# A change to a kernel

A Trainium2 kernel in Tile for eight cores. Each change is traced through the code before it is run; then its result is given, and at the end why.

## The inputs

From the reference program:

~~~python
kernel_name = 'mk_adaln_d1_jaxref_r4_e501ff'
_drawn_inputs = setup_float32
def setup_float32(seed: int=0):
    np.random.seed(seed)
    _w = jnp.asarray
    def _L0_attn_setup():
        import jax, jax.numpy as jnp
        import numpy as np
        N_HEAD = 16
        key = jax.random.key(0)
        k1, k2, k3 = jax.random.split(key, 3)
        B, T, C = (4, 512, 512)
        x = jax.random.normal(k1, (B, T, C), dtype=jnp.float32)
        W_attn = jax.random.normal(k2, (3 * C, C), dtype=jnp.float32) * 0.02
        W_proj = jax.random.normal(k3, (C, C), dtype=jnp.float32) * 0.02
        return {'x': x, 'W_attn': W_attn, 'W_proj': W_proj}
    _L0_attn_in = _L0_attn_setup()
    def _L0_ffn_setup():
        import jax, jax.numpy as jnp
        import numpy as np
        B, P = (32, 64)
        DIMS = [512, 1024, 1024, 512]
        key = jax.random.key(0)
        ks = jax.random.split(key, 7)
        def lin(k, fan_out, fan_in):
            s = 1.0 / np.sqrt(fan_in)
            return jax.random.uniform(k, (fan_out, fan_in), jnp.float32, -s, s)
        return {'classifier_input': jax.random.normal(ks[0], (B, P, DIMS[0]), jnp.float32), 'W1': lin(ks[1], DIMS[1], DIMS[0]), 'b1': jax.random.uniform(ks[2], (DIMS[1],), jnp.float32, -0.02, 0.02), 'W2': lin(ks[3], DIMS[2], DIMS[1]), 'b2': jax.random.uniform(ks[4], (DIMS[2],), jnp.float32, -0.02, 0.02), 'W3': lin(ks[5], DIMS[3], DIMS[2]), 'b3': jax.random.uniform(ks[6], (DIMS[3],), jnp.float32, -0.02, 0.02)}
    _L0_ffn_in = _L0_ffn_setup()
    _L0_c = _w((lambda *s: np.random.randn(*s).astype(np.float32) * 0.05)(8, 512))
    _L0_wmod = _w((lambda *s: np.random.randn(*s).astype(np.float32) * 0.05)(512, 6 * 512) * 512 ** (-0.5))
    _d = {'L0_attn_x': _L0_attn_in['x'], 'L0_attn_W_attn': _L0_attn_in['W_attn'], 'L0_attn_W_proj': _L0_attn_in['W_proj'], 'L0_ffn_W1': _L0_ffn_in['W1'], 'L0_ffn_b1': _L0_ffn_in['b1'], 'L0_ffn_W2': _L0_ffn_in['W2'], 'L0_ffn_b2': _L0_ffn_in['b2'], 'L0_ffn_W3': _L0_ffn_in['W3'], 'L0_ffn_b3': _L0_ffn_in['b3'], 'L0_c': _L0_c, 'L0_wmod': _L0_wmod}
    _x0 = _d['L0_attn_x']
    _d['L0_attn_x'] = jax.random.normal(jax.random.fold_in(jax.random.key(0), 1), (8, 512, 512), dtype=_x0.dtype)
    del _x0
    return _d
def setup_float32(seed=0):
    import zlib
    import numpy as np
    out = dict(_drawn_inputs(seed))
    spreads = {}
    factors = {'L0_attn_W_attn': 8.0,
     'L0_attn_W_proj': 8.0,
     'L0_ffn_W1': 10.56,
     'L0_ffn_b1': 64.0,
     'L0_ffn_b2': 64.0,
     'L0_ffn_b3': 63.723,
     'L0_ffn_W2': 2.973}
    for name, (base, spread) in spreads.items():
        noise = np.random.default_rng([zlib.crc32(name.encode()), seed]).standard_normal(out[name].shape)
        drawn = base * np.exp(spread * noise) if base else spread * noise
        out[name] = jnp.asarray(drawn.astype(out[name].dtype))
    for name, factor in factors.items():
        out[name] = (out[name] * factor).astype(out[name].dtype)
    return out
def setup_inputs():
    return {k: jnp.asarray(v).astype(jnp.bfloat16) for k, v in setup_float32(0).items()}
~~~

## The kernel

This version passes the check below. Lines that stand in the diff are not repeated here, as marked.

~~~python
import concourse.bass as bass
import concourse.tile as tile
from concourse import mybir
from concourse.libnrt import PhysicalAddress, TRN2_NUM_CORES_PER_NODE
from concourse.replica_groups import (
    get_dma_mask_from_physical,
    logical_to_physical_core_id,
)
F32 = mybir.dt.float32
BF16 = mybir.dt.bfloat16
ALU = mybir.AluOpType
ACT = mybir.ActivationFunctionType
AX = mybir.AxisListType
ENG = mybir.EngineType
P = 128
# ... lines 16 to 26 stand in the diff
    phys0 = logical_to_physical_core_id(mine - rank, node)
    me = logical_to_physical_core_id(mine, node)
    target = PhysicalAddress.from_phys(phys0, node_id=node)
    mask = get_dma_mask_from_physical(me, phys0)
    return rank, target.pnc, target.rid, mask
def kernel(tc, ins, outs):
    nc = tc.nc
    x = ins["L0_attn_x"][0]
    c = ins["L0_c"]
    wat, wpr = ins["L0_attn_W_attn"], ins["L0_attn_W_proj"]
    w1, w2, w3 = ins["L0_ffn_W1"], ins["L0_ffn_W2"], ins["L0_ffn_W3"]
    b1, b2, b3 = ins["L0_ffn_b1"], ins["L0_ffn_b2"], ins["L0_ffn_b3"]
    wmod = ins["L0_wmod"]
    out = outs[0]
    V, S, G, T = nc.vector, nc.scalar, nc.gpsimd, nc.tensor
    from contextlib import ExitStack
# ... lines 43 to 68 stand in the diff
        nc.sync.dma_start(out=b_sb[16:20, :], in_=b3.rearrange("(k p) -> k p", p=P))
        nc.sync.dma_start(out=wm[:, :, 1024:3072], in_=wmr[:, :, 1024:3072])
        nc.sync.dma_start_transpose(out=wpT[:], in_=wpr[:, :])
        for f in range(2):
            nc.sync.dma_start_transpose(
                out=w1T[:, :, f * 512:(f + 1) * 512], in_=w1[f * 512:(f + 1) * 512, :])
        for f in range(4):
            nc.sync.dma_start_transpose(
                out=w2T[:, :, f * 256:(f + 1) * 256], in_=w2[f * 256:(f + 1) * 256, :])
        for f in range(2):
            nc.sync.dma_start_transpose(
                out=w3T[:, :, f * 256:(f + 1) * 256], in_=w3[f * 256:(f + 1) * 256, :])
        ident = cp.tile([P, P], BF16, name="ident")
# ... lines 82 to 87 stand in the diff
        V.memset(ones[:], 1.0)
        M = []
        for i in range(4):
# ... lines 91 to 116 stand in the diff
            for j in range(j0, j1):
                for k in range(4):
                    T.matmul(mp[:, j - j0, :], lhsT=wm[:, k, j * P:(j + 1) * P],
                             rhs=sc[:, :, k], start=(k == 0), stop=(k == 3))
            V.tensor_reduce(out=md[:, j0:j1], in_=mp[:], axis=AX.X, op=ALU.add)
        def layernorm(src, dst, w):
            n = len(src)
            st = wk.tile([P, n, 6], F32, name="st" + w)
            mv = wk.tile([P, n, 2], F32, name="mv" + w)
# ... lines 126 to 135 stand in the diff
        xn = cp.tile([P, 4, 512], BF16, name="xn")
        for i in (0, 2):
            layernorm([x_sb[:, i, :], x_sb[:, i + 1, :]], [xn[:, i, :], xn[:, i + 1, :]], "1")
        mod_cols(0, 8)
        V.tensor_scalar(out=md[:, 4:8], in0=md[:, 4:8], scalar1=1.0, scalar2=None, op0=ALU.add)
        h1T = cp.tile([P, 4, 512], BF16, name="h1T")
        for ct in range(4):
            tp = ps.tile([P, 512], BF16, name="tp", tag="s")
            for i in range(4):
                T.transpose(tp[:, i * P:(i + 1) * P], xn[:, i, ct * P:(ct + 1) * P], ident[:])
            if ct % 2:
                S.activation(h1T[:, ct, :], tp[:], ACT.Identity, bias=md[:, ct:ct + 1], scale=md[:, 4 + ct:5 + ct])
# ... lines 148 to 154 stand in the diff
        maskT = cp.tile([P, P], BF16, name="maskT")
        G.memset(maskT[:], 0.0)
        G.affine_select(out=maskT[:], in_=maskT[:], compare_op=ALU.is_ge, fill=-1e30,
                        base=0, pattern=[[1, P]], channel_multiplier=-1)
        sel4 = cp.tile([P, 4], BF16, name="sel4")
        G.memset(sel4[:], 0.0)
        for r in range(4):
            G.affine_select(out=sel4[:], in_=sel4[:], compare_op=ALU.not_equal, fill=-1.0,
                            base=-32 * r, pattern=[[-1, 4]], channel_multiplier=1)
        sel = cp.tile([P, 4, P], BF16, name="sel")
        G.tensor_copy(out=sel[:], in_=sel4[:, :, None].to_broadcast([P, 4, P]))
# ... lines 166 to 363 stand in the diff
                    total = 0
                    for r in range(1, 8):
                        src = logical_to_physical_core_id((arm.logical % TRN2_NUM_CORES_PER_NODE) + r, arm.pa.node_id)
                        me = logical_to_physical_core_id(arm.logical % TRN2_NUM_CORES_PER_NODE, arm.pa.node_id)
                        total += get_dma_mask_from_physical(src, me).bit_count()
# ... lines 369 to 374 stand in the diff
~~~

## The check

Each version is built for the chip and then run in the instruction-level simulator with its race detector on. The run must end, and the outputs must be finite and agree with the reference within bounds. A version can fail by a data race, a semaphore race, a deadlock, NaN or inf, wrong values, a read of memory that it has not written, or a refusal by the build. The simulator fills memory that was never written with NaN and refuses most reads of bytes that still belong to an earlier tile. Tile gives a tile its slot at its first write; tiles of one tag take their slots in the order in which the code first writes them, while other ready work may be reordered; a deadlock over slots is found when the kernel is built.

## Change 1, to the kernel above

~~~diff
--- before.py
+++ after.py
@@ -16,11 +16,71 @@
 BATCH = ("core_a", "core_b", "hbm")
 NG = {0: 4, 1: 2, 2: 1, 3: 1}
 SCALE = float(32.0 ** -0.5)
+SBANKS = 5
+ORDER = (3, 2, 1, 0)
+SPLIT = ((0, 1), (2, 3))
+LEAD = 90
+LOOK = (1, 1)
+TAIL = (-20, -20, -20, -20)
 def input_shard_spec():
     return {
         "L0_attn_x": (BATCH, None, None),
         "L0_c": (BATCH, None),
     }
+class Plan:
+    CROSS, SAME = 0.2, 0.1
+    def __init__(self, slots):
+        self.free = {k: [0.0] * n for k, n in slots.items()}
+        self.left, self.jobs, self.log = [], [], []
+    def add(self, name, prio, cost, run, deps=(), mode=None, take=(), give=(), after=0.0):
+        job = dict(name=name, prio=prio, cost=cost, run=run, deps=[d for d in deps if d], mode=mode,
+                   take=list(take), give=list(give), after=after, end=None, eng=None)
+        self.left.append(job)
+        return job
+    def start(self, job, eng, busy, mode):
+        t = max(busy[eng], job["after"])
+        for d in job["deps"]:
+            if d["end"] is None:
+                return None
+            lag = 0.0 if eng == d["eng"] == "PE" else self.SAME if eng == d["eng"] else self.CROSS
+            t = max(t, d["end"] + lag)
+        for pool in set(job["take"]):
+            n = job["take"].count(pool)
+            have = sorted(self.free[pool])
+            if len(have) < n:
+                return None
+            t = max(t, have[n - 1] + self.CROSS)
+        if eng == "PE" and job["mode"] != mode:
+            t = max(t, busy[eng] + 0.11)
+        return t
+    def trace(self):
+        busy, mode = {"PE": 0.0, "ACT": 0.0, "DVE": 0.0, "POOL": 0.0}, None
+        while self.left:
+            ready = []
+            for job in self.left:
+                best = None
+                for eng, cost in job["cost"].items():
+                    t = self.start(job, eng, busy, mode)
+                    if t is not None and (best is None or t + cost < best[0] + job["cost"][best[1]]):
+                        best = (t, eng)
+                if best:
+                    ready.append((best[0], best[1], job))
+            t0, eng, _ = min(ready, key=lambda r: (r[0], r[2]["prio"]))
+            t, eng, job = min((r for r in ready if r[1] == eng and r[0] <= t0 + 0.15),
+                              key=lambda r: (r[2]["prio"], r[0]))
+            self.left.remove(job)
+            for pool in job["take"]:
+                self.free[pool].sort()
+                self.free[pool].pop(0)
+            if eng == "PE":
+                mode = job["mode"]
+            job["eng"], job["end"] = eng, t + job["cost"][eng]
+            busy[eng] = job["end"]
+            for pool in job["give"]:
+                self.free[pool].append(job["end"])
+            self.log.append((t, job["end"], eng, job["name"]))
+            job["run"](eng)
+        return max(busy.values())
 def rank0_route(arm):
     node, rank = arm.pa.node_id, arm.logical % 8
     mine = arm.logical % TRN2_NUM_CORES_PER_NODE
@@ -43,26 +103,25 @@
     with ExitStack() as ctx:
         cp = ctx.enter_context(tc.sbuf_pool(name="const", bufs=1))
         wk = ctx.enter_context(tc.sbuf_pool(name="work", bufs=2))
-        ps = ctx.enter_context(tc.psum_pool(name="ps", bufs=5))
-        po = ctx.enter_context(tc.psum_pool(name="po", bufs=1))
-        pg = ctx.enter_context(tc.psum_pool(name="pg", bufs=2))
+        ps = ctx.enter_context(tc.psum_pool(name="ps", bufs=SBANKS))
+        pg = ctx.enter_context(tc.psum_pool(name="pg", bufs=8 - SBANKS))
         S.preload_act_table_set("natural_log_exp_and_others")
-        c_sb = cp.tile([4, P], BF16, name="c_sb")
-        nc.sync.dma_start(out=c_sb[:], in_=c[0, :].rearrange("(k p) -> k p", p=P))
         x_sb = cp.tile([P, 4, 512], BF16, name="x_sb")
+        c_sb = cp.tile([P, 4], BF16, name="c_sb")
+        S.dma_start(out=c_sb[:], in_=c[0, :].rearrange("(k p) -> p k", p=P))
         for i in range(4):
             nc.sync.dma_start(out=x_sb[:, i, :], in_=x[i * P:(i + 1) * P, :])
         wm = cp.tile([P, 4, 3072], BF16, name="wm")
         wmr = wmod.rearrange("(k p) j -> p k j", p=P)
-        nc.sync.dma_start(out=wm[:, :, 0:1024], in_=wmr[:, :, 0:1024])
+        for j in (0, 512):
+            nc.sync.dma_start(out=wm[:, :, j:j + 512], in_=wmr[:, :, j:j + 512])
         waT = cp.tile([P, 4, 1536], BF16, name="waT")
         wpT = cp.tile([P, 4, 512], BF16, name="wpT")
         w1T = cp.tile([P, 4, 1024], BF16, name="w1T")
         w2T = cp.tile([P, 8, 1024], BF16, name="w2T")
         w3T = cp.tile([P, 8, 512], BF16, name="w3T")
-        for f in range(3):
-            nc.sync.dma_start_transpose(
-                out=waT[:, :, f * 512:(f + 1) * 512], in_=wat[f * 512:(f + 1) * 512, :])
+        for f0, f1 in ((0, 256), (512, 768), (1024, 1536), (256, 512), (768, 1024)):
+            nc.sync.dma_start_transpose(out=waT[:, :, f0:f1], in_=wat[f0:f1, :])
         b_sb = cp.tile([20, P], BF16, name="b_sb")
         nc.sync.dma_start(out=b_sb[0:8, :], in_=b1.rearrange("(k p) -> k p", p=P))
         nc.sync.dma_start(out=b_sb[8:16, :], in_=b2.rearrange("(k p) -> k p", p=P))
@@ -82,6 +141,15 @@
         G.memset(ident[:], 0.0)
         G.affine_select(out=ident[:], in_=ident[:], compare_op=ALU.not_equal, fill=1.0,
                         base=0, pattern=[[-1, P]], channel_multiplier=1)
+        zero = cp.tile([P, 512], BF16, name="zero")
+        V.memset(zero[:], 0.0)
+        warm = ps.tile([P, 512], F32, name="warm", tag="s")
+        for k in range(20):
+            T.matmul(warm[:], lhsT=zero[:, 0:P], rhs=zero[:], start=True, stop=True)
+        eps = cp.tile([P, 1], F32, name="eps")
+        V.memset(eps[:], 1e-5)
+        one = cp.tile([P, 1], F32, name="one")
+        V.memset(one[:], 1.0)
         mhalf = cp.tile([P, 4], F32, name="mhalf")
         G.memset(mhalf[:], -0.5)
         ones = cp.tile([P, P], BF16, name="ones")
@@ -91,26 +159,19 @@
             m = cp.tile([P, P], BF16, name=f"M{i}")
             V.memset(m[:], 0.0)
             M.append(m)
-        cc2 = wk.tile([4, 2, P], F32, name="cc2")
-        V.tensor_scalar(out=cc2[:, 0, :], in0=c_sb[:], scalar1=0.0, scalar2=None, op0=ALU.min)
-        V.tensor_scalar(out=cc2[:, 1, :], in0=c_sb[:], scalar1=0.0, scalar2=-2.0, op0=ALU.max, op1=ALU.mult)
-        V.tensor_tensor(out=cc2[:, 1, :], in0=cc2[:, 1, :], in1=c_sb[:], op=ALU.add)
-        ce = wk.tile([4, 2, P], F32, name="ce")
-        S.activation(ce[:], cc2[:], ACT.Exp)
-        th = wk.tile([4, P], F32, name="th")
-        V.tensor_scalar(out=th[:], in0=ce[:, 1, :], scalar1=1.0, scalar2=None, op0=ALU.add)
-        V.reciprocal(out=th[:], in_=th[:])
-        V.tensor_tensor(out=th[:], in0=th[:], in1=ce[:, 0, :], op=ALU.mult)
+        ca = wk.tile([P, 4], F32, name="ca")
+        S.activation(ca[:], c_sb[:], ACT.Abs)
+        S.activation(ca[:], ca[:], ACT.Exp, scale=-1.0)
+        S.activation(ca[:], ca[:], ACT.Ln, bias=one[:])
+        th = wk.tile([P, 4], F32, name="th")
+        V.scalar_tensor_tensor(out=th[:], in0=c_sb[:], scalar=0.0, in1=ca[:], op0=ALU.min, op1=ALU.subtract)
+        S.activation(th[:], th[:], ACT.Exp)
         V.tensor_tensor(out=th[:], in0=th[:], in1=c_sb[:], op=ALU.mult)
-        scp = pg.tile([P, 3, 4], BF16, name="scp", tag="g")
+        sc = cp.tile([P, 3, 4], BF16, name="sc")
         for q in range(3):
-            part = wk.tile([4, P], BF16, name="part", bufs=3)
-            V.tensor_copy(out=part[:], in_=th[:])
-            T.transpose(scp[:, q, :], part[:], ident[0:4, 0:4])
+            V.tensor_copy(out=sc[:, q, :], in_=th[:])
             if q < 2:
-                V.tensor_tensor(out=th[:], in0=th[:], in1=part[:], op=ALU.subtract)
-        sc = cp.tile([P, 3, 4], BF16, name="sc")
-        V.tensor_copy(out=sc[:], in_=scp[:])
+                V.tensor_tensor(out=th[:], in0=th[:], in1=sc[:, q, :], op=ALU.subtract)
         md = cp.tile([P, 24], F32, name="md")
         def mod_cols(j0, j1):
             mp = pg.tile([P, j1 - j0, 3], F32, name="mp", tag="g")
@@ -126,10 +187,9 @@
             for k in range(n):
                 V.bn_stats(out=st[:, k, :], in_=src[k])
                 V.bn_aggr(out=mv[:, k, :], in_=st[:, k, :])
-            ve = wk.tile([P, n], F32, name="ve" + w)
-            V.tensor_scalar(out=ve[:], in0=mv[:, :, 1], scalar1=1e-5, scalar2=None, op0=ALU.add)
             rs = wk.tile([P, n], F32, name="rs" + w)
-            G.tensor_tensor(out=rs[:], in0=ve[:], in1=mhalf[:, 0:n], op=ALU.pow)
+            S.activation(rs[:], mv[:, :, 1], ACT.Ln, bias=eps[:])
+            S.activation(rs[:], rs[:], ACT.Exp, scale=-0.5)
             for k in range(n):
                 V.tensor_scalar(out=dst[k], in0=src[k], scalar1=mv[:, k, 0:1], scalar2=rs[:, k:k + 1],
                                 op0=ALU.subtract, op1=ALU.mult)
@@ -148,7 +208,7 @@
             else:
                 V.tensor_scalar(out=h1T[:, ct, :], in0=tp[:], scalar1=md[:, 4 + ct:5 + ct],
                                 scalar2=md[:, ct:ct + 1], op0=ALU.mult, op1=ALU.add)
-        maskn = cp.tile([P, P], F32, name="maskn")
+        maskn = cp.tile([P, P], BF16, name="maskn")
         G.memset(maskn[:], 0.0)
         G.affine_select(out=maskn[:], in_=maskn[:], compare_op=ALU.is_ge, fill=-1e30,
                         base=0, pattern=[[-1, P]], channel_multiplier=1)
@@ -166,198 +226,288 @@
         QT = cp.tile([P, 4, 512], BF16, name="QT")
         KT = cp.tile([P, 4, 512], BF16, name="KT")
         vsb = cp.tile([P, 4, 512], BF16, name="vsb")
-        def qk(g):
-            for ft, dst in ((g, QT), (4 + g, KT)):
-                qp = pg.tile([P, 512], F32, name="qp", tag="g")
+        plan = Plan({"s": SBANKS, "g": 8 - SBANKS})
+        add = plan.add
+        def cols(n):
+            return n / 1950.0
+        def copy(dst, src):
+            def run(eng):
+                if eng == "ACT":
+                    S.activation(dst, src[0], ACT.Copy)
+                else:
+                    V.tensor_copy(out=dst, in_=src[0])
+            return run
+        EVAC = {"ACT": 0.5, "DVE": 0.62}
+        def qk(g, prio):
+            out = []
+            for ft, dst, after in ((g, QT, 2.7 * (g > 1)), (4 + g, KT, 3.9 * (g > 1))):
+                qp = []
+                def mm(eng, ft=ft, qp=qp):
+                    qp.append(pg.tile([P, 512], F32, name="qp", tag="g")[:])
+                    for ct in range(4):
+                        T.matmul(qp[0], lhsT=waT[:, ct, ft * P:(ft + 1) * P], rhs=h1T[:, ct, :],
+                                 start=(ct == 0), stop=(ct == 3))
+                m = add(f"qk{ft}", prio, {"PE": cols(2048)}, mm, take="g", after=after)
+                out.append(add(f"qke{ft}", prio, EVAC, copy(dst[:, g, :], qp), [m], give="g"))
+            return out
+        def vproj(i, prio):
+            vp = []
+            def mm(eng):
+                vp.append(pg.tile([P, 512], F32, name="vp", tag="g")[:])
                 for ct in range(4):
-                    T.matmul(qp[:], lhsT=waT[:, ct, ft * P:(ft + 1) * P], rhs=h1T[:, ct, :],
+                    T.matmul(vp[0], lhsT=h1T[:, ct, i * P:(i + 1) * P], rhs=waT[:, ct, 1024:1536],
                              start=(ct == 0), stop=(ct == 3))
-                S.activation(dst[:, g, :], qp[:], ACT.Copy)
-        def vproj(i):
-            vp = pg.tile([P, 512], F32, name="vp", tag="g")
-            for ct in range(4):
-                T.matmul(vp[:], lhsT=h1T[:, ct, i * P:(i + 1) * P], rhs=waT[:, ct, 1024:1536],
-                         start=(ct == 0), stop=(ct == 3))
-            S.activation(vsb[:, i, :], vp[:], ACT.Copy)
+            m = add(f"v{i}", prio, {"PE": cols(2048)}, mm, take="g", after=1.5)
+            return add(f"ve{i}", prio, EVAC, copy(vsb[:, i, :], vp), [m], give="g")
         gb_sb = cp.tile([P, 3, 512], BF16, name="gb_sb")
-        wpS = cp.tile([P, 4, 512], BF16, name="wpS")
-        w3S = cp.tile([P, 8, 512], BF16, name="w3S")
-        w1S = cp.tile([P, 4, 1024], BF16, name="w1S")
         bT = cp.tile([P, 20], F32, name="bT")
         b1T = cp.tile([P, 8], F32, name="b1T")
-        def fold_gates():
-            bp = pg.tile([P, 20], BF16, name="bp", tag="g")
-            T.transpose(bp[:], b_sb[:], ident[0:20, 0:20])
-            V.tensor_copy(out=bT[:], in_=bp[:])
-            mod_cols(8, 24)
-            V.tensor_scalar(out=md[:, 16:20], in0=md[:, 16:20], scalar1=1.0, scalar2=None, op0=ALU.add)
-            gate = cp.tile([P, 12], F32, name="gate")
-            for o, j in ((0, 8), (4, 20)):
-                ab = wk.tile([P, 4], F32, name="ab")
-                V.tensor_scalar(out=ab[:], in0=md[:, j:j + 4], scalar1=-1.0, scalar2=0.25, op0=ALU.mult, op1=ALU.max)
-                V.tensor_tensor(out=ab[:], in0=ab[:], in1=md[:, j:j + 4], op=ALU.max)
-                sg = wk.tile([P, 4], F32, name="sg")
-                V.tensor_scalar(out=sg[:], in0=md[:, j:j + 4], scalar1=0.0, scalar2=2.0, op0=ALU.is_ge, op1=ALU.mult)
-                V.scalar_tensor_tensor(out=gate[:, o:o + 4], in0=sg[:], scalar=-1.0, in1=ab[:], op0=ALU.add, op1=ALU.mult)
-            V.tensor_tensor(out=gate[:, 8:12], in0=gate[:, 4:8], in1=bT[:, 16:20], op=ALU.mult)
+        gate = cp.tile([P, 12], F32, name="gate")
+        def folds(prio):
+            reduced = []
+            for half in (0, 1):
+                j0, mp = 8 + 8 * half, []
+                def mm(eng, j0=j0, mp=mp):
+                    mp.append(pg.tile([P, 8, 3], F32, name="mp", tag="g"))
+                    for j in range(8):
+                        for k in range(4):
+                            T.matmul(mp[0][:, j, :], lhsT=wm[:, k, (j0 + j) * P:(j0 + j + 1) * P],
+                                     rhs=sc[:, :, k], start=(k == 0), stop=(k == 3))
+                def red(eng, j0=j0, mp=mp):
+                    V.tensor_reduce(out=md[:, j0:j0 + 8], in_=mp[0][:], axis=AX.X, op=ALU.add)
+                m = add(f"mod{half}", prio, {"PE": 0.9}, mm, take="g", after=11.4)
+                reduced.append(add(f"modr{half}", prio, {"DVE": 0.1}, red, [m], give="g"))
+            bp = []
+            def biasT(eng):
+                bp.append(pg.tile([P, 20], BF16, name="bp", tag="g"))
+                T.transpose(bp[0][:], b_sb[:], ident[0:20, 0:20])
+            bt = add("bt", prio, {"PE": 0.05}, biasT, take="g", after=5.5)
+            bt = add("btc", prio, {"DVE": 0.1}, lambda eng: V.tensor_copy(out=bT[:], in_=bp[0][:]), [bt], give="g")
+            def gates(eng):
+                md2 = md[:, 8:24].rearrange("p (a b) -> p a b", b=4)[:, 0:4:3, :]
+                ab = wk.tile([P, 2, 4], F32, name="ab")
+                sg = wk.tile([P, 2, 4], F32, name="sg")
+                V.tensor_scalar(out=ab[:], in0=md2, scalar1=-1.0, scalar2=0.25, op0=ALU.mult, op1=ALU.max)
+                V.tensor_scalar(out=sg[:], in0=md2, scalar1=0.0, scalar2=2.0, op0=ALU.is_ge, op1=ALU.mult)
+                V.tensor_tensor(out=ab[:], in0=ab[:], in1=md2, op=ALU.max)
+                V.tensor_scalar(out=md[:, 16:20], in0=md[:, 16:20], scalar1=1.0, scalar2=None, op0=ALU.add)
+                V.scalar_tensor_tensor(out=gate[:, 0:8].rearrange("p (a b) -> p a b", b=4), in0=sg[:], scalar=-1.0,
+                                       in1=ab[:], op0=ALU.add, op1=ALU.mult)
+                V.tensor_tensor(out=gate[:, 8:12], in0=gate[:, 4:8], in1=bT[:, 16:20], op=ALU.mult)
+            gt = add("gates", prio, {"DVE": 0.85}, gates, reduced + [bt])
+            rows = []
             for q in range(3):
-                gp = pg.tile([P, 512], F32, name="gp", tag="g")
-                for ct in range(4):
-                    dg = wk.tile([P, P], BF16, name="dg", bufs=4)
-                    G.tensor_scalar(out=dg[:], in0=ident[:], scalar1=gate[:, q * 4 + ct:q * 4 + ct + 1], scalar2=None, op0=ALU.mult)
-                    T.matmul(gp[:, ct * P:(ct + 1) * P], lhsT=ones[:], rhs=dg[:], start=True, stop=True)
-                S.activation(gb_sb[:, q, :], gp[:], ACT.Copy)
-                if q == 0:
-                    G.tensor_tensor(out=wpS[:], in0=wpT[:], in1=gb_sb[:, 0:1, :].to_broadcast([P, 4, 512]), op=ALU.mult)
-        def fold_w1():
-            for ct in range(4):
-                V.tensor_scalar(out=w1S[:, ct, :], in0=w1T[:, ct, :], scalar1=md[:, 16 + ct:17 + ct], scalar2=None, op0=ALU.mult)
-            sbr = wk.tile([P, 4], BF16, name="sbr")
-            V.tensor_copy(out=sbr[:], in_=md[:, 12:16])
-            b1p = pg.tile([P, 8], F32, name="b1p", tag="g")
-            for ft in range(8):
-                for ct in range(4):
-                    T.matmul(b1p[:, ft:ft + 1], lhsT=w1T[:, ct, ft * P:(ft + 1) * P], rhs=sbr[:, ct:ct + 1],
-                             start=(ct == 0), stop=(ct == 3))
-            V.tensor_tensor(out=b1T[:], in0=b1p[:], in1=bT[:, 0:8], op=ALU.add)
-        def fold_w3():
-            for hh in range(2):
-                G.tensor_tensor(out=w3S[:, hh * 4:hh * 4 + 4, :], in0=w3T[:, hh * 4:hh * 4 + 4, :],
-                                in1=gb_sb[:, 1:2, :].to_broadcast([P, 4, 512]), op=ALU.mult)
+                dgs, gp = [], []
+                def diag(eng, q=q, dgs=dgs):
+                    for ct in range(4):
+                        dg = wk.tile([P, P], BF16, name="dg", bufs=12)
+                        V.tensor_scalar(out=dg[:], in0=ident[:], scalar1=gate[:, q * 4 + ct:q * 4 + ct + 1],
+                                        scalar2=None, op0=ALU.mult)
+                        dgs.append(dg)
+                def spread(eng, dgs=dgs, gp=gp):
+                    gp.append(pg.tile([P, 512], F32, name="gp", tag="g")[:])
+                    for ct in range(4):
+                        T.matmul(gp[0][:, ct * P:(ct + 1) * P], lhsT=ones[:], rhs=dgs[ct][:], start=True, stop=True)
+                d = add(f"diag{q}", prio + q, {"DVE": 0.65}, diag, [gt])
+                m = add(f"gp{q}", prio + q, {"PE": cols(512)}, spread, [d], take="g")
+                rows.append(add(f"gpe{q}", prio + q, EVAC, copy(gb_sb[:, q, :], gp), [m], give="g"))
+            wps = [add(f"wp{c}", prio + 1, {"DVE": 0.35}, lambda eng, c=c: V.tensor_tensor(
+                out=wpT[:, c, :], in0=wpT[:, c, :], in1=gb_sb[:, 0, :], op=ALU.mult), [rows[0]], after=13.5)
+                for c in range(4)]
+            b1p, sbr = [], wk.tile([P, 4], BF16, name="sbr")
+            def b1mm(eng):
+                b1p.append(pg.tile([P, 8], F32, name="b1p", tag="g"))
+                for ft in range(8):
+                    for ct in range(4):
+                        T.matmul(b1p[0][:, ft:ft + 1], lhsT=w1T[:, ct, ft * P:(ft + 1) * P], rhs=sbr[:, ct:ct + 1],
+                                 start=(ct == 0), stop=(ct == 3))
+            sb = add("sbr", prio + 1, {"DVE": 0.08}, lambda eng: V.tensor_copy(out=sbr[:], in_=md[:, 12:16]), reduced)
+            m = add("b1mm", prio + 2, {"PE": 0.9}, b1mm, [sb], take="g", after=17.5)
+            b1 = add("b1", prio + 2, {"DVE": 0.1}, lambda eng: V.tensor_tensor(
+                out=b1T[:], in0=b1p[0][:], in1=bT[:, 0:8], op=ALU.add), [m, bt], give="g")
+            w1s = [add(f"w1{c}", prio + 3, {"DVE": 0.41}, lambda eng, c=c: V.tensor_scalar(
+                out=w1T[:, c, :], in0=w1T[:, c, :], scalar1=md[:, 16 + c:17 + c], scalar2=None, op0=ALU.mult),
+                [gt, m]) for c in range(4)]
+            w3s = [add(f"w3{c}", prio + 3, {"POOL": 2.05}, lambda eng, c=c: G.tensor_tensor(
+                out=w3T[:, 2 * c:2 * c + 2, :], in0=w3T[:, 2 * c:2 * c + 2, :],
+                in1=gb_sb[:, 1:2, :].to_broadcast([P, 2, 512]), op=ALU.mult), [rows[1]], after=31.0) for c in range(4)]
+            return wps, rows, w1s + [b1], w3s
         aT = [cp.tile([P, 4, P], BF16, name=f"aT{i}") for i in range(4)]
-        def att_scores(i, g0):
-            ng = NG[i]
-            tiles = [ps.tile([P, ng, (i + 1) * P], F32, name="sq", tag="s") for r in range(4)]
-            for gi in range(ng):
+        st_jobs = []
+        def attention(i, g0, prio, qkdeps, vdeps):
+            ng, n = NG[i], i + 1
+            w = ng * n * P
+            name = f"{i}{g0}"
+            sq, mp, mT, sk, PT = {}, [], [], [], []
+            def scores(rs):
+                def run(eng):
+                    for r in rs:
+                        sq[r] = ps.tile([P, ng, n * P], F32, name="sq", tag="s")
+                    for r in rs:
+                        T.matmul(sq[r][:, :, i * P:n * P], lhsT=ident[:], rhs=maskn[:, None, :].to_broadcast([P, ng, P]),
+                                 start=True, stop=False, skip_group_check=True)
+                    for gi in range(ng):
+                        for r in rs:
+                            pr = slice(32 * r, 32 * r + 32)
+                            T.matmul(sq[r][:, gi, :], lhsT=QT[pr, g0 + gi, i * P:n * P], rhs=KT[pr, g0 + gi, 0:n * P],
+                                     start=False, stop=(gi == ng - 1), skip_group_check=True)
+                return run
+            mx = []
+            for rs, look in zip(SPLIT, LOOK):
+                before = st_jobs[-look] if len(st_jobs) >= look else None
+                m = add(f"S{name}.{rs[0]}", prio - LEAD, {"PE": len(rs) * cols(ng * P) + cols(w) + 0.11}, scores(rs), qkdeps + [before],
+                        mode=32, take="s" * len(rs))
+                for r in rs:
+                    mx.append(add(f"mx{name}.{r}", prio - LEAD, {"DVE": w / 960.0 + 0.065}, lambda eng, r=r: V.tensor_reduce(
+                        out=M[i][:, 32 * r + g0:32 * r + g0 + ng], in_=sq[r][:], axis=AX.X, op=ALU.max), [m], give="s"))
+            def maxT(eng):
+                mp.append(ps.tile([P, P], BF16, name="mtp", tag="s"))
+                T.transpose(mp[0][:], M[i][:], ident[:])
+            def maxcopy(eng):
+                mT.append(wk.tile([P, P], BF16, name="mT", bufs=3))
+                V.tensor_copy(out=mT[0][:], in_=mp[0][:])
+            m = add(f"mtp{name}", prio, {"PE": 0.07}, maxT, mx, take="s")
+            mt = add(f"mT{name}", prio - 1, {"DVE": 0.14}, maxcopy, [m], give="s")
+            def probs(eng):
                 for r in range(4):
-                    pr = slice(32 * r, 32 * r + 32)
-                    T.matmul(tiles[r][:, gi, :], lhsT=QT[pr, g0 + gi, i * P:(i + 1) * P],
-                             rhs=KT[pr, g0 + gi, 0:(i + 1) * P], start=True, stop=True)
-            for r in range(4):
-                dgb = tiles[r][:, :, i * P:(i + 1) * P]
-                V.tensor_tensor(out=dgb, in0=dgb, in1=maskn[:, None, :].to_broadcast([P, ng, P]), op=ALU.add)
-                V.tensor_reduce(out=M[i][:, 32 * r + g0:32 * r + g0 + ng], in_=tiles[r][:], axis=AX.X, op=ALU.max)
-            mp = ps.tile([P, P], BF16, name="mtp", tag="s")
-            T.transpose(mp[:], M[i][:], ident[:])
-            mT = wk.tile([P, P], BF16, name="mT", bufs=3)
-            V.tensor_copy(out=mT[:], in_=mp[:])
-            return mT
-        def att_probs(i, g0, mT):
-            ng, n = NG[i], i + 1
-            tiles = [ps.tile([P, ng, n, P], F32, name="sk", tag="s") for r in range(4)]
-            for r in range(4):
-                T.matmul(tiles[r][:, :, i, :], lhsT=ident[:], rhs=maskT[:, None, :].to_broadcast([P, ng, P]),
-                         start=True, stop=False, skip_group_check=True)
-            for gi in range(ng):
-                for j in range(n):
+                    sk.append(ps.tile([P, ng, n, P], F32, name="sk", tag="s"))
+                for r in range(4):
+                    T.matmul(sk[r][:, :, i, :], lhsT=ident[:], rhs=maskT[:, None, :].to_broadcast([P, ng, P]),
+                             start=True, stop=False, skip_group_check=True)
+                for gi in range(ng):
+                    for j in range(n):
+                        for r in range(4):
+                            pr = slice(32 * r, 32 * r + 32)
+                            T.matmul(sk[r][:, gi, j, :], lhsT=KT[pr, g0 + gi, j * P:(j + 1) * P],
+                                     rhs=QT[pr, g0 + gi, i * P:n * P], start=False, stop=False, skip_group_check=True)
+                for gi in range(ng):
                     for r in range(4):
                         pr = slice(32 * r, 32 * r + 32)
-                        T.matmul(tiles[r][:, gi, j, :], lhsT=KT[pr, g0 + gi, j * P:(j + 1) * P],
-                                 rhs=QT[pr, g0 + gi, i * P:(i + 1) * P],
-                                 start=False, stop=False, skip_group_check=True)
-            for gi in range(ng):
-                for r in range(4):
-                    pr = slice(32 * r, 32 * r + 32)
-                    T.matmul(tiles[r][:, gi, :, :], lhsT=sel[pr, g0 + gi, :],
-                             rhs=mT[pr, None, :].to_broadcast([32, n, P]),
-                             start=False, stop=(gi == ng - 1), skip_group_check=True)
-            PT = wk.tile([P, 4, ng, n, P], BF16, name="PT", bufs=3)
-            for r in range(4):
-                S.activation(PT[:, r], tiles[r][:], ACT.Exp, scale=SCALE)
-            return PT
-        def att_out(i, g0, PT):
-            ng, n = NG[i], i + 1
+                        T.matmul(sk[r][:, gi, :, :], lhsT=sel[pr, g0 + gi, :], rhs=mT[0][pr, None, :].to_broadcast([32, n, P]),
+                                 start=False, stop=(gi == ng - 1), skip_group_check=True)
+                PT.append(wk.tile([P, 4, ng, n, P], BF16, name="PT", bufs=3))
+            m = add(f"ST{name}", prio, {"PE": 4 * cols(ng * P) + 2 * cols(w) + 0.15}, probs, [mt], mode=32, take="ssss")
+            st_jobs.append(m)
+            ex = [add(f"ex{name}.{r}", prio, {"ACT": w / 1200.0 + 0.06}, lambda eng, r=r: S.activation(
+                PT[0][:, r], sk[r][:], ACT.Exp, scale=SCALE), [m], give="s") for r in range(4)]
             nsub = min(ng, 2)
+            done = []
             for s0 in range(0, ng, nsub):
-                av = po.tile([P, 2, nsub, P], F32, name="av", tag="o")
-                for kind in (1, 0):
-                    for gi in range(nsub):
-                        for j in range(n):
-                            for r in range(4):
-                                h = (g0 + s0 + gi) * 4 + r
-                                lhsT = ones[:, 0:32] if kind else vsb[:, j, h * 32:(h + 1) * 32]
-                                T.matmul(av[32 * r:32 * r + 32, kind, gi, :], lhsT=lhsT,
-                                         rhs=PT[:, r, s0 + gi, j, :], start=(j == 0), stop=(j == n - 1))
-                rec = wk.tile([P, nsub, P], F32, name="rec")
-                S.activation(rec[:], av[:, 1], ACT.Ln)
-                S.activation(rec[:], rec[:], ACT.Exp, scale=-1.0)
-                V.tensor_tensor(out=aT[i][:, g0 + s0:g0 + s0 + nsub, :], in0=av[:, 0], in1=rec[:], op=ALU.mult)
-        x1b = [None] * 4
-        xt = [None] * 4
+                av, rec = [], []
+                def outs(eng, s0=s0, av=av):
+                    av.append(pg.tile([P, 2, nsub, P], F32, name="av", tag="g"))
+                    for kind in (1, 0):
+                        for gi in range(nsub):
+                            for j in range(n):
+                                for r in range(4):
+                                    h = (g0 + s0 + gi) * 4 + r
+                                    lhsT = ones[:, 0:32] if kind else vsb[:, j, h * 32:(h + 1) * 32]
+                                    T.matmul(av[0][32 * r:32 * r + 32, kind, gi, :], lhsT=lhsT,
+                                             rhs=PT[0][:, r, s0 + gi, j, :], start=(j == 0), stop=(j == n - 1))
+                def logden(eng, av=av, rec=rec):
+                    rec.append(wk.tile([P, nsub, P], F32, name="rec", bufs=3))
+                    S.activation(rec[0][:], av[0][:, 1], ACT.Ln)
+                m = add(f"AV{name}.{s0}", prio, {"PE": 2 * nsub * n * (cols(P) + 0.004) + 0.05}, outs, ex + vdeps, mode="col", take="g")
+                ln = add(f"ln{name}", prio - 1, {"ACT": 0.06 + nsub * 0.107}, logden, [m])
+                er = add(f"er{name}", prio - 1, {"ACT": 0.1 + nsub * 0.107}, lambda eng, rec=rec: S.activation(
+                    rec[0][:], rec[0][:], ACT.Exp, scale=-1.0), [ln])
+                done.append(add(f"mu{name}", prio, {"DVE": 0.07 + nsub * 0.134}, lambda eng, s0=s0, av=av, rec=rec: V.tensor_tensor(
+                    out=aT[i][:, g0 + s0:g0 + s0 + nsub, :], in0=av[0][:, 0], in1=rec[0][:], op=ALU.mult), [er], give="g"))
+            return done
         res = cp.tile([P, 4, 512], BF16, name="res")
-        land = cp.tile([P, 8, 4, 512], BF16, name="land")
-        def post(i):
-            yp = pg.tile([P, 512], F32, name="yp", tag="g")
-            for ct in range(4):
-                T.matmul(yp[:], lhsT=aT[i][:, ct, :], rhs=wpS[:, ct, :], start=(ct == 0), stop=(ct == 3))
-            x1 = wk.tile([P, 512], BF16, name="x1")
-            V.tensor_tensor(out=x1[:], in0=yp[:], in1=x_sb[:, i, :], op=ALU.add)
+        land = cp.tile([P, 7, 4, 512], BF16, name="land")
+        def ffn(i, prio, heads, wps, rows, w1s, w3s):
+            yp, tp2, op = [], [], []
+            x1 = cp.tile([P, 512], BF16, name=f"x1{i}")
             xb = cp.tile([P, 512], F32, name=f"x1b{i}")
-            G.tensor_tensor(out=xb[:], in0=x1[:], in1=gb_sb[:, 2, :], op=ALU.add)
-            x1b[i] = xb
-            xn2 = wk.tile([P, 512], BF16, name="xn2")
-            layernorm([x1[:]], [xn2[:]], "2")
-            tp2 = pg.tile([P, 4, P], BF16, name="tp2", tag="g")
-            for ct in range(4):
-                T.transpose(tp2[:, ct, :], xn2[:, ct * P:(ct + 1) * P], ident[:])
-            h2 = wk.tile([P, 4, P], BF16, name="h2")
-            S.activation(h2[:], tp2[:], ACT.Copy)
-            xt[i] = h2
-        def relu(k, dst, src, bias):
-            if k % 2:
-                V.tensor_scalar(out=dst, in0=src, scalar1=bias, scalar2=0.0, op0=ALU.add, op1=ALU.max)
-            else:
-                S.activation(dst, src, ACT.Relu, bias=bias)
-        def ffn(i):
-            g1 = wk.tile([P, 8, P], BF16, name="g1")
-            g2 = wk.tile([P, 8, P], BF16, name="g2")
-            def part(w, nk, src, dst, bt, b0, f0):
-                fp = pg.tile([P, 4, P], F32, name="fp", tag="g")
-                for f in range(4):
-                    for ct in range(nk):
-                        T.matmul(fp[:, f, :], lhsT=w[:, ct, (f0 + f) * P:(f0 + f + 1) * P], rhs=src[:, ct, :],
-                                 start=(ct == 0), stop=(ct == nk - 1))
-                for f in range(4):
-                    relu(f, dst[:, f0 + f, :], fp[:, f, :], bt[:, b0 + f0 + f:b0 + f0 + f + 1])
-            def last():
-                op = pg.tile([P, 512], F32, name="op", tag="g")
-                for ct in range(8):
-                    T.matmul(op[:], lhsT=g2[:, ct, :], rhs=w3S[:, ct, :], start=(ct == 0), stop=(ct == 7))
-                V.tensor_tensor(out=res[:, i, :], in0=op[:], in1=x1b[i][:], op=ALU.add)
-            return [lambda f0=f0: part(w1S, 4, xt[i], g1, b1T, 0, f0) for f0 in (0, 4)] + \
-                   [lambda f0=f0: part(w2T, 8, g1, g2, bT, 8, f0) for f0 in (0, 4)] + [last]
-        steps = [(i, g0) for i in (3, 2, 1, 0) for g0 in range(0, 4, NG[i])]
-        todo = {0: [lambda: qk(1), fold_gates], 1: [lambda: qk(2)], 2: [lambda: qk(3), fold_w1], 3: [fold_w3]}
-        qk(0)
-        mts = {steps[0]: att_scores(*steps[0])}
-        for i in range(4):
-            vproj(i)
-        pend = []
-        for n, st in enumerate(steps):
-            for job in todo.get(n, []):
-                job()
-            PT = att_probs(*st, mts[st])
-            if n + 1 < len(steps):
-                mts[steps[n + 1]] = att_scores(*steps[n + 1])
-            att_out(*st, PT)
-            if st[1] + NG[st[0]] == 4:
-                post(st[0])
-                pend.append((st[0], ffn(st[0])))
-            left = len([s for s in steps if s[0] == st[0] and s[1] > st[1]])
-            for i, parts in pend:
-                if i != st[0]:
-                    k = -(-len(parts) // (left + 1))
-                    for _ in range(k):
-                        parts.pop(0)()
-        for i, parts in pend:
-            for pt in parts:
-                pt()
+            st = wk.tile([P, 6], F32, name="st2", bufs=4)
+            mv = wk.tile([P, 2], F32, name="mv2", bufs=4)
+            ve = wk.tile([P, 1], F32, name="ve2", bufs=4)
+            rs = wk.tile([P, 1], F32, name="rs2", bufs=4)
+            xn2 = wk.tile([P, 512], BF16, name="xn2", bufs=4)
+            h2 = wk.tile([P, 4, P], BF16, name="h2", bufs=4)
+            g1 = wk.tile([P, 8, P], BF16, name="g1", bufs=4)
+            g2 = wk.tile([P, 8, P], BF16, name="g2", bufs=4)
+            def proj(eng):
+                yp.append(pg.tile([P, 512], F32, name="yp", tag="g")[:])
+                for ct in range(4):
+                    T.matmul(yp[0], lhsT=aT[i][:, ct, :], rhs=wpT[:, ct, :], start=(ct == 0), stop=(ct == 3))
+            def stats(eng):
+                V.bn_stats(out=st[:], in_=x1[:])
+                V.bn_aggr(out=mv[:], in_=st[:])
+                V.tensor_scalar(out=ve[:], in0=mv[:, 1:2], scalar1=1e-5, scalar2=None, op0=ALU.add)
+            def flip(eng):
+                tp2.append(pg.tile([P, 4, P], BF16, name="tp2", tag="g")[:])
+                for ct in range(4):
+                    T.transpose(tp2[0][:, ct, :], xn2[:, ct * P:(ct + 1) * P], ident[:])
+            m = add(f"pj{i}", prio, {"PE": cols(2048)}, proj, heads + wps, take="g")
+            m = add(f"x1{i}", prio, {"DVE": 0.62}, lambda eng: V.tensor_tensor(
+                out=x1[:], in0=yp[0], in1=x_sb[:, i, :], op=ALU.add), [m], give="g")
+            bs = add(f"bs{i}", prio, {"DVE": 1.0}, stats, [m])
+            pw = add(f"pw{i}", prio, {"POOL": 0.6}, lambda eng: G.tensor_tensor(
+                out=rs[:], in0=ve[:], in1=mhalf[:, 0:1], op=ALU.pow), [bs])
+            xbj = add(f"xb{i}", prio + 5, {"POOL": 1.15}, lambda eng: G.tensor_tensor(
+                out=xb[:], in0=x1[:], in1=gb_sb[:, 2, :], op=ALU.add), [m, rows[2], pw])
+            m = add(f"xn{i}", prio, {"DVE": 0.34}, lambda eng: V.tensor_scalar(
+                out=xn2[:], in0=x1[:], scalar1=mv[:, 0:1], scalar2=rs[:], op0=ALU.subtract, op1=ALU.mult), [pw])
+            m = add(f"tp{i}", prio, {"PE": cols(512)}, flip, [m], take="g")
+            ins_ = [add(f"h2{i}", prio, EVAC, copy(h2[:], tp2), [m], give="g")] + w1s
+            for l, (w, nk, src, dst, bt, b0, after) in enumerate(((w1T, 4, h2, g1, b1T, 0, 0.0), (w2T, 8, g1, g2, bT, 8, 25.6))):
+                outs_ = []
+                for f0 in (0, 4):
+                    fp = []
+                    ms = []
+                    for f in range(4):
+                        def mm(eng, f=f, f0=f0, fp=fp, w=w, nk=nk, src=src):
+                            if not fp:
+                                fp.append(pg.tile([P, 4, P], F32, name="fp", tag="g"))
+                            for ct in range(nk):
+                                T.matmul(fp[0][:, f, :], lhsT=w[:, ct, (f0 + f) * P:(f0 + f + 1) * P], rhs=src[:, ct, :],
+                                         start=(ct == 0), stop=(ct == nk - 1))
+                        ms.append(add(f"f{l + 1}{i}.{f0 + f}", prio + 1 + l + f0 / 10 - f / 100, {"PE": nk * cols(P)}, mm, ins_ + ms[-1:],
+                                      take="" if ms else "g", after=after))
+                    def relus(eng, f0=f0, fp=fp, dst=dst, bt=bt, b0=b0):
+                        for f in range(4):
+                            d, sr = dst[:, f0 + f, :], fp[0][:, f, :]
+                            bias = bt[:, b0 + f0 + f:b0 + f0 + f + 1]
+                            if eng == "DVE":
+                                V.tensor_scalar(out=d, in0=sr, scalar1=bias, scalar2=0.0, op0=ALU.add, op1=ALU.max)
+                            else:
+                                S.activation(d, sr, ACT.Relu, bias=bias)
+                    outs_.append(add(f"r{l + 1}{i}.{f0}", prio + 1 + l + f0 / 10, {"DVE": 0.82, "ACT": 1.02}, relus, ms, give="g"))
+                ins_ = outs_
+            ms = []
+            for c in range(0, 8, 2):
+                def mm(eng, c=c):
+                    if not c:
+                        op.append(pg.tile([P, 512], F32, name="op", tag="g")[:])
+                    for ct in (c, c + 1):
+                        T.matmul(op[0], lhsT=g2[:, ct, :], rhs=w3T[:, ct, :], start=(ct == 0), stop=(ct == 7))
+                ms.append(add(f"f3{i}.{c}", prio + 3, {"PE": cols(1024)}, mm, ins_ + w3s + ms[-1:], take="" if ms else "g"))
+            return add(f"res{i}", prio + 3, {"DVE": 0.62}, lambda eng: V.tensor_tensor(
+                out=res[:, i, :], in0=op[0], in1=xb[:], op=ALU.add), [ms[-1], xbj], give="g")
+        qks, vs = {}, []
+        for g in range(4):
+            qks[g] = qk(g, 100 * g - 30)
+            if g == 0:
+                vs = [vproj(i, 50) for i in range(4)]
+        wps, rows, w1s, w3s = folds(260)
+        prio = 100
+        for k, i in enumerate(ORDER):
+            heads = []
+            for g0 in range(0, 4, NG[i]):
+                deps = [d for g in range(g0, g0 + NG[i]) for d in qks[g]]
+                heads += attention(i, g0, prio, deps, vs)
+                prio += 100
+            ffn(i, prio + TAIL[k], heads, wps, rows, w1s, w3s)
+        with tc.manual_schedule(engines={ENG.PE, ENG.Activation, ENG.DVE}):
+            PLAN_END = plan.trace()
         with tc.collective(replica_groups=[list(range(8))], shared_outs=[land[:]], sems=4) as cc:
             for arm in tc.SwitchCoreId([ENG.Pool, ENG.SP]):
                 rank, pnc, rid, mask = rank0_route(arm)
                 if rank:
                     for i in range(4):
-                        cc.remote_dma(land[:, rank, i, :], res[:, i, :], remote_sem=cc.sems[i],
+                        cc.remote_dma(land[:, rank - 1, i, :], res[:, i, :], remote_sem=cc.sems[i],
                                       pid=pnc, routing_id=rid, dma_engine_mask=mask)
                 else:
                     cc.wait_entry_barrier(synchronizes=[land[:]])
@@ -369,6 +519,6 @@
                     for i in range(4):
                         nc.sync.dma_start(out=out[0, i * P:(i + 1) * P, :], in_=res[:, i, :])
                     for i in range(4):
-                        cc.wait_inc(cc.sems[i], total, acquire=[land[:, 1:8, i, :]])
+                        cc.wait_inc(cc.sems[i], total, acquire=[land[:, :, i, :]])
                         nc.sync.dma_start(
-                            out=out[1:8, i * P:(i + 1) * P, :].rearrange("b p o -> p b o"), in_=land[:, 1:8, i, :])
+                            out=out[1:8, i * P:(i + 1) * P, :].rearrange("b p o -> p b o"), in_=land[:, :, i, :])
~~~

### Trace

**1. The hunks in diff order.**
- Header: constants `SBANKS=5`, `SPLIT`, `LEAD`, `LOOK`, `TAIL`, and a Python class `Plan` that orders jobs while the kernel is built.
- Pools: `ps` 5 banks, `pg` 3 banks, `po` gone. `c_sb` becomes [128,4], loaded on the ACT queue. `wm` and `waT` loads are split.
- New `zero`, `warm` (tag s), `eps`, `one`. SiLU is rebuilt on [P,4], and `scp`/`part` go.
- Layernorm "1" takes its rsqrt on ACT through Ln and Exp.
- `maskn` becomes BF16.
- QK, V, folds, attention and FFN become plan jobs. `wpT`, `w1T`, `w3T` are scaled in place, and tag "o" becomes "g".
- `land` shrinks from 8 to 7 rows, with indices shifted by one.

**2. Space.** PSUM: 5 + 3 = 8 banks of 2 KiB. The largest tiles are `av` (2·2·128·4 = 2048 B) and `sq`/`sk` with ng·n = 4, 3, 4, 4, so at most 2048 B. One bank each.

SBUF, const, bytes per partition: x_sb 4096, wm 24576, waT 12288, wpT 4096, w1T 8192, w2T 16384, w3T 8192, zero 1024, M 1024, xn 4096, h1T 4096, sel 1024, QT/KT/vsb 12288, gb_sb 3072, aT 4096, res 4096, land 28672, x1 4096, x1b 8192, and b_sb/ident/ones/masks 1280: 154880. Work: PT 3·4096, dg 12·256, rec 3·1024, mT 768, xn2 and h2 4096 each, g1 and g2 8192 each: 43776. The sum is 198656 plus under 2 KiB of small tiles, against roughly 208 KiB = 212992 usable. Fits.

**3. SiLU and its operands.** `c[0, :].rearrange("(k p) -> p k", p=P)` puts c[k·128+p] at [p,k], the layout that `rhs=sc[:, :, k]` needs. Is the source with a 128-element last step refused? The Trainium skill's DMA page says a non-contiguous last dim lowers to one descriptor per element, which is a cost: 512 descriptors. No printed line shows a builder check on it, so a small risk stays.

Arithmetic: Abs, Exp(−|c|), Ln(·+1), then min(c,0) − that, Exp: the sigmoid. Times c gives SiLU. `one` is memset before its use. `sc` takes three bf16 residues; the subtraction reads `sc[:, q, :]` just written. Equivalent.

**4. Layernorm.** `Ln(var + eps)` then `Exp(-0.5·)` gives the same rsqrt. `eps` is [P,1] F32, written by VectorE beforehand. `mhalf` is still written for the later `pow`. Closed.

**5. The mask by matmul.** First write per bank: `sq[r][:, :, i*P:n*P]` with `start=True`, then QK matmuls with `start=False` over all n·128 columns. Do off-diagonal columns add to stale data? By the Trainium skill's PSUM page, `first_mm` clears the bits of the whole bank on the quadrants written; M=128 covers all four. So columns 0..i·128 are overwritten and the diagonal adds. For i=3, ng=1: columns 384..511 are masked, 0..383 overwritten. For i=0, ng=4: all 512 are masked, then each gi adds 128.

Orientation: `ident.T @ maskn` is maskn, rows q and columns k, keeping q ≥ k. −1e30 is finite in bf16 and 0·(−1e30) is zero. Row tiles r=0 and r=1 write separate `sq[r]` banks, so two row tiles never share one. Correct.

**6. Do the plan's slots hold?** A take removes entries and is possible only once `give` jobs have already run, so tracing order never has more than 5 "s" or 3 "g" tiles live. Can holders block each other? S takes 2, released by `mx`; `mtp` takes 1, released by `mT`; ST takes 4 at once, released by `ex`. AV is released by `mu` through `ln`, `er`; `fp` by four matmuls and `relus`; `op` by `res`. No holder itself takes more of its pool before its give, so `ready` is likely never empty for lack of slots. `warm` precedes the plan and has no reader to wait for.

**7. Work tiles that the plan does not count.** `dg`: 12 tiles, 12 slots. FFN tiles: 4 calls, 4 slots. `rec` is live only while its `av` is, so at most 3 of 3. `mT`: S(k+1) depends on `st_jobs[-1]` = ST(k), the reader of mT(k), so one live.

`PT` has 3 slots: could ex(k+3) be emitted before AV(k)? AV(k) has priority 100+100k, ahead of S(k+1) at 110+100k. It needs `ex`, `vs` and one g bank. V jobs have priority 50. mod0, mod1 and bt can hold all three g banks after 11.4, but their DVE jobs fit in the gap between the last `mx` and the next ones, since the score chain is serial. AV(k) slips by about a group, not three. No cycle found, though the full schedule was not simulated by hand.

**8. Tracing order against data.** Jobs run only after their `deps` have an end, so writes are traced before reads.
- `wpT`: rows[0] → `wps` → `pj`.
- `w1T`: `b1mm` reads unscaled weights, and `w1s` has deps `[gt, m]` with m = b1mm; f1 waits for `w1s + [b1]`.
- `w3T`: rows[1] → `w3s` → f3.
- `bT`: bt → b1 → f1 → f2.
- `xb` waits for rows[2], `res` for `xbj`.
- `aT[i]`: `heads` covers every g0, and for i=0 both s0=0 and 2.
- `M[i]`: mx of the next g0 follows ST, hence the transpose.

Late binding: loop variables used in deferred bodies are bound as defaults (`r=r`, `s0=s0`, `f0=f0`, `c=c`), and `rs` in `ffn` is not reassigned. Closed.

**9. Gates.** `md[:, 8:24]` viewed as (a 4)(b 4) and sliced `0:4:3` picks a=0 and a=3: columns 8:12 and 20:24, as before. The +1 on 16:20 comes after both reductions and before `w1s`; `sbr` reads 12:16 only.

**10. Engines and banks.** Pool jobs (`pw`, `xb`, `w3`) touch SBUF only. Each VectorE two-input op has one PSUM input at most (`yp`, `op`, `av`, `b1p`). All readers of a bank depend on the last PE job into it; `relus` runs on a single engine. In `av`, each (kind, gi) group ends before the next `start` in that quadrant. Abs and Relu are fillers in every table set, by the Trainium skill's ScalarE page, and the natural-log set holds Exp and Ln.

**11. Loads and the gather.** `waT` chunks 0–256, 512–768, 1024–1536, 256–512, 768–1024 cover 0–1536 once. Transposes stay on the SP queue, and the new ACT DMA is plain. `land[:, rank - 1]` for ranks 1..7 fills 0..6; waits acquire `land[:, :, i, :]` and the store sends 7 rows to `out[1:8]`. Semaphores and `total` are unchanged.

**12. Weighing.** No certain fault was found. The riskiest new access is the QK accumulation over the masked bank, closed by `start=True` on the mask matmul clearing the whole bank. Residual risks are a build refusal around the strided `c` load and an unseen cycle over `PT` under the fixed order. The forecast is a pass.

Verdict before the run: it passes the check (chance of passing: 83 in 100).

### Result

The version passed the check.

## Why change 1 passed

A near version deadlocked:

~~~text
concourse.bass_interp.DeadlockException: Deadlock detected!
Tile mT_783 (needed by I-784, InstTensorCopy from kernel.py::365) is waiting for a slot of tag 'mT' (without tag= or offset=, a tile's tag is its name) of pool 'work' (bufs=3); all of that tag's slots are held by mT_579, mT_741, mT_771.
Tile sq_787 (needed by I-789, InstMatmult from kernel.py::345) is waiting for a slot of tag 's' of pool 'ps' (bufs=5); all of that tag's slots are held by mtp_774, sq_762, sq_777, sq_778, sq_786.
If the tiles on a line above must be live at the same time, raise bufs= for their tag or give some of them another tag.
[cut]
~~~

From that version to this one:

~~~diff
--- before.py
+++ after.py
@@ -21,4 +21,5 @@
 SPLIT = ((0, 1), (2, 3))
 LEAD = 90
+LOOK = (1, 1)
 TAIL = (-20, -20, -20, -20)
 def input_shard_spec():
@@ -333,4 +334,5 @@
             return wps, rows, w1s + [b1], w3s
         aT = [cp.tile([P, 4, P], BF16, name=f"aT{i}") for i in range(4)]
+        st_jobs = []
         def attention(i, g0, prio, qkdeps, vdeps):
             ng, n = NG[i], i + 1
@@ -352,6 +354,7 @@
                 return run
             mx = []
-            for rs in SPLIT:
-                m = add(f"S{name}.{rs[0]}", prio - LEAD, {"PE": len(rs) * cols(ng * P) + cols(w) + 0.11}, scores(rs), qkdeps,
+            for rs, look in zip(SPLIT, LOOK):
+                before = st_jobs[-look] if len(st_jobs) >= look else None
+                m = add(f"S{name}.{rs[0]}", prio - LEAD, {"PE": len(rs) * cols(ng * P) + cols(w) + 0.11}, scores(rs), qkdeps + [before],
                         mode=32, take="s" * len(rs))
                 for r in rs:
@@ -385,4 +388,5 @@
                 PT.append(wk.tile([P, 4, ng, n, P], BF16, name="PT", bufs=3))
             m = add(f"ST{name}", prio, {"PE": 4 * cols(ng * P) + 2 * cols(w) + 0.15}, probs, [mt], mode=32, take="ssss")
+            st_jobs.append(m)
             ex = [add(f"ex{name}.{r}", prio, {"ACT": w / 1200.0 + 0.06}, lambda eng, r=r: S.activation(
                 PT[0][:, r], sk[r][:], ACT.Exp, scale=SCALE), [m], give="s") for r in range(4)]
~~~

The easiest place to break was slot order between score groups. Every `S` job has priority `prio - LEAD`, so a later group's scores may be traced as soon as two "s" banks are free. The line that keeps this in bounds is `before = st_jobs[-look] if len(st_jobs) >= look else None` with `LOOK = (1, 1)`: both `S` jobs of a group depend on the previous group's `ST`, the last reader of the previous `mT`.

The near version gave `S` only `qkdeps`. Its scores, `mtp` and `mT` could run ahead of `ST`. The message shows this: mT_579, mT_741 and mT_771 hold all three 'mT' slots, and mT_783 needs a fourth for an `InstTensorCopy`. The five "s" slots are held by mtp_774, sq_762, sq_777, sq_778 and sq_786, while sq_787 waits. `Plan` counts only "s" and "g", so it takes the "mT" copy as free to run; the real pool has `bufs=3`. Likely the stalled copy keeps mtp_774 held, and `ST`, which frees an `mT` and needs four "s" banks, cannot go first; the message is cut before that part.

With the dependency, one `mT` at a time awaits its `ST`, so three slots suffice.

On a chip. No chip run of this version is shown, and a pass in the simulator leaves that open.

The trace in hindsight. The forecast was right. Step 7 decided it: "S(k+1) depends on `st_jobs[-1]` = ST(k), the reader of mT(k), so one live" is the protection that the near version lacked.

Step 2 holds: its list "b_sb/ident/ones/masks 1280" is five 256-byte rows, the listed const items add up to 154880, and with work 43776 that is 198656, below 212992.

Step 6 is true of the plan, where `ready` is never empty for lack of slots, but it is no proof for the build: it covers the plan's counts only, not "mT" or "PT".

Step 7's `PT` bound was a guess. The pass settles that and the strided `c` load.

To carry over. When a build-time planner fixes engine order but models only some pools, check each unmodelled tag (here `mT`, `PT`) for how many tiles the planned order can keep live, and find the dependency that bounds it by `bufs`.
